# A change to a kernel

A Trainium2 kernel in Tile for eight cores. Each change is traced through the code before it is run; then its result is given, and at the end why.

## The inputs

From the reference program:

~~~python
kernel_name = 'mk_prb_d1_jaxref_r4_a8c214'
_drawn_inputs = setup_float32
def setup_float32(seed: int=0):
    np.random.seed(seed)
    _w = jnp.asarray
    def _L0_attn_setup():
        import jax, jax.numpy as jnp
        import numpy as np
        LAMBDA_0 = 1.0
        EPS = 1e-06
        key = jax.random.key(0)
        ks = jax.random.split(key, 5)
        B, T, D, H = (4, 512, 256, 128)
        x = jax.random.normal(ks[0], (B, T, D), dtype=jnp.float32)
        Wq = jax.random.normal(ks[1], (H, D), dtype=jnp.float32) * D ** (-0.5)
        Wk = jax.random.normal(ks[2], (H, D), dtype=jnp.float32) * D ** (-0.5)
        Wv = jax.random.normal(ks[3], (H, D), dtype=jnp.float32) * D ** (-0.5)
        Wo = jax.random.normal(ks[4], (D, H), dtype=jnp.float32) * H ** (-0.5)
        bq = jnp.zeros((H,), jnp.float32)
        bk = jnp.zeros((H,), jnp.float32)
        bv = jnp.zeros((H,), jnp.float32)
        bo = jnp.zeros((D,), jnp.float32)
        return {'x': x, 'Wq': Wq, 'bq': bq, 'Wk': Wk, 'bk': bk, 'Wv': Wv, 'bv': bv, 'Wo': Wo, 'bo': bo}
    _L0_attn_in = _L0_attn_setup()
    def _L0_ffn_setup():
        import jax, jax.numpy as jnp
        import numpy as np
        IN_DIM = 256
        OUT_DIM = 256
        NUM_EXPERTS = 8
        TOP_K = 2
        key = jax.random.key(0)
        ks = jax.random.split(key, 5)
        s = 1.0 / np.sqrt(IN_DIM)
        x = jax.random.normal(ks[0], (4, 512, IN_DIM), dtype=jnp.float32)
        Wg = jax.random.uniform(ks[1], (IN_DIM, NUM_EXPERTS), jnp.float32, -s, s)
        bg = jnp.zeros((NUM_EXPERTS,), jnp.float32)
        We = jax.random.uniform(ks[2], (NUM_EXPERTS, OUT_DIM, IN_DIM), jnp.float32, -s, s)
        be = jax.random.uniform(ks[3], (NUM_EXPERTS, OUT_DIM), jnp.float32, -s, s)
        return {'x': x, 'Wg': Wg, 'bg': bg, 'We': We, 'be': be}
    _L0_ffn_in = _L0_ffn_setup()
    _d = {'L0_attn_x': _L0_attn_in['x'], 'L0_attn_Wq': _L0_attn_in['Wq'], 'L0_attn_bq': _L0_attn_in['bq'], 'L0_attn_Wk': _L0_attn_in['Wk'], 'L0_attn_bk': _L0_attn_in['bk'], 'L0_attn_Wv': _L0_attn_in['Wv'], 'L0_attn_bv': _L0_attn_in['bv'], 'L0_attn_Wo': _L0_attn_in['Wo'], 'L0_attn_bo': _L0_attn_in['bo'], 'L0_ffn_Wg': _L0_ffn_in['Wg'], 'L0_ffn_bg': _L0_ffn_in['bg'], 'L0_ffn_We': _L0_ffn_in['We'], 'L0_ffn_be': _L0_ffn_in['be']}
    _x0 = _d['L0_attn_x']
    _d['L0_attn_x'] = jax.random.normal(jax.random.fold_in(jax.random.key(0), 1), (4, 2048, 256), dtype=_x0.dtype)
    del _x0
    return _d
def setup_float32(seed=0):
    import zlib
    import numpy as np
    out = dict(_drawn_inputs(seed))
    spreads = {'L0_attn_bq': (0.0, 0.1),
     'L0_attn_bk': (0.0, 0.1),
     'L0_attn_bv': (0.0, 0.1),
     'L0_attn_bo': (0.0, 2.0),
     'L0_ffn_bg': (0.0, 2.0)}
    factors = {'L0_ffn_Wg': 8.0, 'L0_ffn_We': 8.0, 'L0_ffn_be': 191.986}
    for name, (base, spread) in spreads.items():
        noise = np.random.default_rng([zlib.crc32(name.encode()), seed]).standard_normal(out[name].shape)
        drawn = base * np.exp(spread * noise) if base else spread * noise
        out[name] = jnp.asarray(drawn.astype(out[name].dtype))
    for name, factor in factors.items():
        out[name] = (out[name] * factor).astype(out[name].dtype)
    return out
def setup_inputs():
    return {k: jnp.asarray(v).astype(jnp.bfloat16) for k, v in setup_float32(0).items()}
~~~

## The kernel

This version passes the check below.

~~~python
from concourse import mybir, bass
from concourse.libnrt import PhysicalAddress
from concourse.masks import make_identity, make_upper_triangular
from concourse.replica_groups import logical_to_physical_core_id, get_dma_mask_from_physical
import numpy as np
BF = mybir.dt.bfloat16
FH = mybir.dt.float16
F32 = mybir.dt.float32
U32 = mybir.dt.uint32
AL = mybir.AluOpType
AF = mybir.ActivationFunctionType
AX = mybir.AxisListType
E = mybir.EngineType
NT = 8
PIECES = [(0, 2), (2, 4), (4, 6), (6, 7), (7, 8)]
NPIECE = len(PIECES)
NS_STEPS = 5
S_MAX = 64.0
GROUPS = [(0, 2, 9, 7.2), (2, 5, 6, 3.0), (5, 8, 5, 1.9)]
WARM = 8
RES_MAX = 4e-4
TR_TOL = 0.15
ROB_S, ROB_NS = 2048.0, 8
ROB_A, ROB_K = 130.0, 46
T_SEQ = ["s0", "f3", "s1", "p0", "f2", "s2", "p1", "f2", "s0", "f2", "s1", "f2", "s0", "f2", "s1", "f2", "s0", "f2", "s2", "f2",
         "s0", "f2", "s1", "f2", "s0", "f2", "s2", "f2", "s0", "s0", "s1", "s2", "f12", "z0", "z1", "z2", "f2", "g6", "z3", "f2"]
def input_shard_spec():
    return {"L0_attn_x": (("core_a", "core_b"), "hbm", None),
            "L0_ffn_We": (("core_a", "core_b", "hbm"), None, None)}
def cheb_roots(K, a, b):
    k = np.arange(K)
    lam = (a + b) / 2 + (b - a) / 2 * np.cos(np.pi * (2 * k + 1) / (2 * K))
    last = max(lam)
    order, rem = [], [v for v in lam if v != last]
    gx = np.linspace(a, b, 400)
    cur = np.ones(400)
    while rem:
        best = min(rem, key=lambda l: np.max(np.abs(cur * (1 - gx / l))))
        rem.remove(best)
        order.append(best)
        cur = cur * (1 - gx / best)
    return [float(v) for v in order + [last]]
def ns_schedule(b, steps):
    c = 2.0 / (1.0 + b)
    lo = c
    scs = []
    for _ in range(steps):
        lo2 = 1 - (1 - lo) ** 2
        sc = 2.0 / (lo2 + 1.0)
        scs.append(sc)
        lo = lo2 * sc
    return c, scs
def kernel(tc, ins, outs):
    nc = tc.nc
    V, A, G, T = nc.vector, nc.scalar, nc.gpsimd, nc.tensor
    out = outs[0]
    x = ins["L0_attn_x"]
    xv = x[:, :, :].rearrange("b (n p) d -> p (b n) d", p=128)
    outv = out[:, :, :].rearrange("b (h n p) d -> (b h) p n d", h=2, p=128)
    gT_dram = nc.dram_tensor("gT_scratch", [8, NT * 128], FH)
    gams = [cheb_roots(K, 1.0, hi) for _, _, K, hi in GROUPS]
    c_ns, scs = ns_schedule(S_MAX, NS_STEPS)
    X0 = 512.0
    from contextlib import ExitStack
    with ExitStack() as es:
        P = es.enter_context(tc.sbuf_pool(name="sb", bufs=1))
        PN = es.enter_context(tc.psum_pool(name="pn", bufs=4))
        PW = es.enter_context(tc.psum_pool(name="pw", bufs=4))
        def sb(shape, dt, name):
            return P.tile(shape, dt, name=name)
        def pn(name, dt=F32, n=512):
            return PN.tile([128, n], dt, name=name, tag="n")
        def pw(name, dt=F32, n=512):
            return PW.tile([128, n], dt, name=name, tag="w")
        recv = sb([128, 8, NT, 256], BF, "recv")
        srecv = sb([128, 128], FH, "srecv")
        mrecv = sb([128, 256], BF, "mrecv")
        weT = sb([128, 8, 512], BF, "weT")
        osb = sb([128, NT, 256], BF, "osb")
        V.memset(srecv[:], 0.0)
        V.memset(mrecv[:], 0.0)
        cc = es.enter_context(tc.collective(
            replica_groups=[list(range(8))], shared_outs=[recv[:], srecv[:], mrecv[:], weT[:]], sems=3 + 2 * NPIECE))
        x_sb = sb([128, NT, 256], BF, "x_sb")
        wnat = sb([128, 3, 256], BF, "wnat")
        wo = sb([128, 2, 128], BF, "wo")
        brow = sb([128, 2, 128], BF, "brow")
        bv = sb([128, 1], BF, "bv")
        wg = sb([128, 2, 8], BF, "wg")
        bgb = sb([128, 8], BF, "bgb")
        be = sb([8, 256], BF, "be")
        beb = sb([128, 256], FH, "beb")
        bvo = sb([128, 256], FH, "bvo")
        gT = sb([128, NT, 128], FH, "gT")
        bo8 = sb([8, 256], BF, "bo8")
        we = sb([128, 2, 256], BF, "we")
        V.memset(brow[:], 0.0)
        A.preload_act_table_set("natural_log_exp_and_others")
        for i in range(4):
            nc.sync.dma_start(out=x_sb[:, 2 * i:2 * i + 2, :], in_=xv[:, 2 * i:2 * i + 2, :])
            if i == 1:
                nc.sync.dma_start(out=wnat[:, 0, :], in_=ins["L0_attn_Wk"][:, :])
        nc.sync.dma_start(out=brow[0:1, 0, :], in_=ins["L0_attn_bk"][:].unsqueeze(0))
        nc.sync.dma_start(out=wg[:], in_=ins["L0_ffn_Wg"][:, :].rearrange("(a p) e -> p a e", p=128))
        nc.sync.dma_start(out=bgb[:], in_=ins["L0_ffn_bg"][:].unsqueeze(0).to_broadcast([128, 8]))
        nc.sync.dma_start(out=wnat[:, 1, :], in_=ins["L0_attn_Wq"][:, :])
        nc.sync.dma_start(out=wo[:], in_=ins["L0_attn_Wo"][:, :].rearrange("(a p) h -> p a h", p=128))
        nc.sync.dma_start(out=wnat[:, 2, :], in_=ins["L0_attn_Wv"][:, :])
        nc.sync.dma_start(out=we[:], in_=ins["L0_ffn_We"][0, :, :].rearrange("(a p) i -> p a i", p=128))
        nc.sync.dma_start(out=brow[0:1, 1, :], in_=ins["L0_attn_bq"][:].unsqueeze(0))
        nc.sync.dma_start(out=bv[:], in_=ins["L0_attn_bv"][:].unsqueeze(1))
        nc.sync.dma_start(out=be[:], in_=ins["L0_ffn_be"][:, :])
        nc.sync.dma_start(out=bo8[:], in_=ins["L0_attn_bo"][:].unsqueeze(0).to_broadcast([8, 256]))
        warm = sb([128, 512], FH, "warm")
        acc = sb([128, 4], F32, "acc")
        lim = sb([1, 2, 4], F32, "lim")
        G.memset(acc[:], 0.0)
        G.memset(lim[:, 0, :], -1.0)
        G.memset(lim[:, 1, :], RES_MAX)
        G.memset(lim[:, 0, 3:4], 128.0 - TR_TOL)
        G.memset(lim[:, 1, 3:4], 128.0 + TR_TOL)
        ones32 = sb([128, 1], F32, "ones32")
        G.memset(ones32[:], 1.0)
        junk = sb([128, 3, 128], FH, "junk")
        junk2 = sb([128, 128], FH, "junk2")
        oks = sb([1, 2, 4], F32, "oks")
        okf = sb([1, 1], F32, "okf")
        oku = sb([1, 1], U32, "oku")
        ys7 = sb([128, 128], FH, "ys7")
        V.memset(warm[:], 0.0)
        epst = sb([128, 2], F32, "epst")
        V.memset(epst[:, 0:1], 1e-5)
        V.memset(epst[:, 1:2], 1e-19)
        ident = sb([128, 128], FH, "ident")
        make_identity(nc, ident[:])
        identb = sb([128, 128], BF, "identb")
        make_identity(nc, identb[:])
        ones = sb([128, 128], FH, "ones")
        V.memset(ones[:], 1.0)
        V.memset(beb[:], 0.0)
        V.memset(bvo[:], 0.0)
        V.memset(gT[:], 0.0)
        triu = sb([128, 128], FH, "triu")
        make_upper_triangular(nc, triu[:], val=1.0, diag=True)
        iota8 = sb([128, 8], F32, "iota8")
        G.iota(iota8[:], pattern=[[1, 8]], base=0, channel_multiplier=0, allow_small_or_imprecise_dtypes=True)
        im2 = sb([128, 128], FH, "im2")
        ix0 = sb([128, 128], FH, "ix0")
        idg = [sb([128, 128], FH, "idg%d" % gi) for gi in range(3)]
        scaled = [(im2[:], -2.0), (ix0[:], X0)]
        i1g, ig = [], []
        for gi, gam in enumerate(gams):
            i1g.append(sb([128, 128], FH, "i1g%d" % gi))
            ig.append(sb([128, len(gam), 128], FH, "ig%d" % gi))
            scaled.append((i1g[gi][:], 1.0 - gam[0]))
            scaled += [(ig[gi][:, k, :], gam[0] - gam[k]) for k in range(1, len(gam) - 1)]
        scaled += [(idg[gi][:], 1.0 / gam[0]) for gi, gam in enumerate(gams)]
        for i, (t, f) in enumerate(scaled):
            A.mul(t, ident[:], f) if i < 5 else G.tensor_scalar(t, ident[:], f, None, AL.mult)
        def bc(t, n, m=128):
            return t.unsqueeze(1).to_broadcast([128, n, m])
        def fl(t):
            return t.rearrange("p n t -> p (n t)")
        st = sb([128, NT, 6], F32, "st")
        mv = sb([128, NT, 2], F32, "mv")
        rstd = sb([128, NT], F32, "rstd")
        xn = sb([128, NT, 256], FH, "xn")
        xnT = sb([128, 2, NT, 128], FH, "xnT")
        wkT = sb([128, 2, 128], FH, "wkT")
        wqT = sb([128, 2, 128], FH, "wqT")
        wvoT = sb([128, 2, 256], FH, "wvoT")
        woT = sb([128, 256], BF, "woT")
        weM = sb([128, 2, 256], BF, "weM")
        q_ = sb([128, NT, 128], FH, "q_")
        u = sb([128, NT, 128], FH, "u")
        scr = sb([128, 4, 128], BF, "scr")
        ss = sb([128, NT], F32, "ss")
        kn = sb([128, NT], F32, "kn")
        rn = sb([128, NT], F32, "rn")
        vws = sb([128, NT, 256], BF, "vws")
        s_ = sb([128, NT], F32, "s_")
        ssum = sb([128, 128], FH, "ssum")
        b4 = sb([128, 128], FH, "b4")
        lg = sb([128, NT, 8], F32, "lg")
        with tc.manual_schedule(engines={E.PE, E.Activation, E.DVE}):
            pwm = pn("pwm")
            pk = [pn("pk0"), pn("pk1")]
            psum_s = pn("ps_s")
            def dummy(n):
                for _ in range(n):
                    T.matmul(pwm[:], lhsT=warm[:, 0:128], rhs=warm[:], start=True, stop=True)
            def stats(n):
                V.bn_stats(st[:, n, :], x_sb[:, n, :])
            def aggr(n):
                V.bn_aggr(mv[:, n, :], st[:, n, :])
            def rs(n0):
                A.activation(rstd[:, n0:n0 + 2], mv[:, n0:n0 + 2, 1], AF.Ln, bias=epst[:, 0:1], scale=1.0)
                A.activation(rstd[:, n0:n0 + 2], rstd[:, n0:n0 + 2], AF.Exp, scale=-0.5)
            def norm(n):
                V.tensor_scalar(xn[:, n, :], x_sb[:, n, :], mv[:, n, 0:1], rstd[:, n:n + 1], AL.subtract, AL.mult)
            def xtr(n0, eng):
                pt = pw("pt", FH, 1024)
                for i in range(2):
                    for c in range(2):
                        T.transpose(pt[:, (c * 2 + i) * 128:(c * 2 + i + 1) * 128], xn[:, n0 + i, c * 128:(c + 1) * 128], ident[:])
                (A.copy if eng is A else V.tensor_copy)(xnT[:, :, n0:n0 + 2, :], pt[:, 0:512].rearrange("p (c n t) -> p c n t", c=2, n=2))
            def kproj(n0):
                for n in (n0, n0 + 1):
                    for c in range(2):
                        T.matmul(pk[n // 4][:, (n % 4) * 128:(n % 4 + 1) * 128], lhsT=xnT[:, c, n, :], rhs=wkT[:, c, :], start=False, stop=(c == 1 and n % 4 == 3))
            def kbias(g):
                T.matmul(pk[g][:], lhsT=ones[:], rhs=brow[:, 0:1, :].to_broadcast([128, 4, 128]), start=True, stop=False)
            def pks(n):
                return pk[n // 4][:, (n % 4) * 128:(n % 4 + 1) * 128]
            def ksq(n, eng):
                if eng is A:
                    A.activation(scr[:, n % 4, :], pks(n), AF.Square, accum_out=ss[:, n:n + 1])
                else:
                    V.scalar_tensor_tensor(scr[:, n % 4, :], pks(n), 1.0, pks(n), AL.mult, AL.mult, accum_out=ss[:, n:n + 1])
            def knorm(g):
                sl = slice(4 * g, 4 * g + 4)
                A.activation(kn[:, sl], ss[:, sl], AF.Ln, bias=epst[:, 1:2], scale=1.0)
                A.activation(kn[:, sl], kn[:, sl], AF.Exp, scale=0.5)
            def krec(g):
                sl = slice(4 * g, 4 * g + 4)
                V.tensor_scalar(kn[:, sl], kn[:, sl], 1e-6, None, AL.add)
                V.reciprocal(rn[:, sl], kn[:, sl])
            def umul(n, eng):
                if eng is A:
                    A.mul(u[:, n, :], pks(n), rn[:, n:n + 1])
                else:
                    V.tensor_scalar(u[:, n, :], pks(n), rn[:, n:n + 1], None, AL.mult)
            def wetr():
                pt = pw("pte", BF, 1024)
                for c in range(2):
                    for a in range(2):
                        o = (c * 2 + a) * 128
                        T.transpose(pt[:, o:o + 128], we[:, a, c * 128:(c + 1) * 128], identb[:])
                return pt
            def utu(n, dst, first, last):
                T.matmul(dst[:, 0:128], lhsT=u[:, n, :], rhs=u[:, n, :], start=(n == first), stop=(n == last))
            def qproj(g):
                pq = pw("pq")
                T.matmul(pq[:], lhsT=ones[:], rhs=brow[:, 1:2, :].to_broadcast([128, 4, 128]), start=True, stop=False)
                for n in range(4 * g, 4 * g + 4):
                    for c in range(2):
                        T.matmul(pq[:, (n % 4) * 128:(n % 4 + 1) * 128], lhsT=xnT[:, c, n, :], rhs=wqT[:, c, :], start=False, stop=(c == 1 and n == 4 * g + 3))
                return pq
            def qev(g, pq):
                A.copy(fl(q_[:, 4 * g:4 * g + 4]), pq[:])
            def sdot(n):
                V.scalar_tensor_tensor(scr[:, n % 4, :], u[:, n, :], 1.0, q_[:, n, :], AL.mult, AL.mult, accum_out=s_[:, n:n + 1])
            def smul(g):
                sl = slice(4 * g, 4 * g + 4)
                V.tensor_tensor(s_[:, sl], s_[:, sl], kn[:, sl], AL.mult)
            def vproj(i, eng):
                pv = pw("pv")
                T.matmul(pv[:], lhsT=ones[:], rhs=bvo[:].unsqueeze(1).to_broadcast([128, 2, 256]), start=True, stop=False)
                for n in (2 * i, 2 * i + 1):
                    for c in range(2):
                        T.matmul(pv[:, (n % 2) * 256:(n % 2 + 1) * 256], lhsT=xnT[:, c, n, :], rhs=wvoT[:, c, :], start=False, stop=(c == 1 and n % 2 == 1))
                return pv
            def vev(i, pv):
                A.mul(vws[:, 2 * i, :], pv[:, 0:256], s_[:, 2 * i:2 * i + 1])
                V.tensor_scalar(vws[:, 2 * i + 1, :], pv[:, 256:512], s_[:, 2 * i + 1:2 * i + 2], None, AL.mult)
            mx = sb([128, NT, 8], F32, "mx")
            mi = sb([128, NT, 8], U32, "mi")
            mif = sb([128, NT, 2], F32, "mif")
            lg2 = sb([128, NT, 8], F32, "lg2")
            sel = sb([128, NT, 8], F32, "sel")
            sel2 = sb([128, NT, 8], F32, "sel2")
            ex = sb([128, NT, 8], F32, "ex")
            gs = sb([128, NT], F32, "gs")
            gate = sb([128, NT, 8], FH, "gate")
            dummy(WARM)
            stats(0)
            stats(1)
            stats(2)
            aggr(0)
            aggr(1)
            rs(0)
            stats(3)
            stats(4)
            aggr(2)
            aggr(3)
            rs(2)
            ptk = pw("ptk", BF, 1024)
            for c in range(2):
                T.transpose(ptk[:, c * 128:(c + 1) * 128], wnat[:, 0, c * 128:(c + 1) * 128], identb[:])
            norm(0)
            norm(1)
            V.tensor_copy(fl(wkT[:]), ptk[:, 0:256])
            xtr(0, A)
            kbias(0)
            kbias(1)
            stats(5)
            norm(2)
            norm(3)
            aggr(4)
            aggr(5)
            rs(4)
            xtr(2, A)
            kproj(0)
            dummy(2)
            stats(6)
            stats(7)
            aggr(6)
            aggr(7)
            rs(6)
            norm(4)
            norm(5)
            kproj(2)
            ptq = pw("ptq", BF, 1024)
            for c in range(2):
                T.transpose(ptq[:, c * 128:(c + 1) * 128], wnat[:, 1, c * 128:(c + 1) * 128], identb[:])
                T.transpose(ptq[:, (2 + c) * 128:(3 + c) * 128], wo[:, c, :], identb[:])
            norm(6)
            norm(7)
            ksq(0, A)
            ksq(1, A)
            xtr(4, A)
            pe_ = wetr()
            V.tensor_copy(fl(wqT[:]), ptq[:, 0:256])
            V.tensor_copy(woT[:], ptq[:, 256:512])
            ksq(2, A)
            ksq(3, A)
            knorm(0)
            xtr(6, V)
            kproj(4)
            pvo = pw("pvo")
            for c in range(2):
                T.matmul(pvo[:, c * 256:(c + 1) * 256], lhsT=wnat[:, 2, c * 128:(c + 1) * 128], rhs=woT[:], start=True, stop=True)
            kproj(6)
            pb = pn("pb")
            T.matmul(pb[0:1, 0:256], lhsT=bv[:], rhs=woT[:], start=True, stop=True)
            pl = pw("pl")
            for n in range(NT):
                for c in range(2):
                    T.matmul(pl[:, n * 8:(n + 1) * 8], lhsT=xnT[:, c, n, :], rhs=wg[:, c, :], start=(n == 0 and c == 0), stop=(n == NT - 1 and c == 1))
            V.tensor_copy(fl(weM[:]), pe_[:, 0:512])
            krec(0)
            for n in range(4):
                umul(n, V)
            for n in range(4, NT):
                ksq(n, A)
            knorm(1)
            V.tensor_tensor(lg[:], pl[:, 0:64].rearrange("p (n e) -> p n e", e=8), bc(bgb[:], NT, 8), AL.add)
            for n in range(4):
                V.max(mx[:, n, :], lg[:, n, :])
            qproj0 = qproj(0)
            for n in range(4):
                utu(n, psum_s, 0, NT - 1)
            dummy(1)
            krec(1)
            umul(4, V)
            umul(5, V)
            umul(6, A)
            umul(7, A)
            A.copy(fl(wvoT[:]), pvo[:])
            A.copy(bvo[0:1, :], pb[0:1, 0:256])
            qev(0, qproj0)
            qproj1 = qproj(1)
            for n in range(4, NT):
                utu(n, psum_s, 0, NT - 1)
            for n in range(4, NT):
                V.max(mx[:, n, :], lg[:, n, :])
            V.tensor_copy(ssum[:], psum_s[:, 0:128])
            V.tensor_tensor(lg2[:], lg[:], mx[:, :, 0:1].to_broadcast([128, NT, 8]), AL.subtract)
            for n in range(NT):
                V.max_index(mi[:, n, :], mx[:, n, :], lg[:, n, :])
            pu = pn("pu")
            for n in range(4):
                utu(n, pu, 0, 3)
            i8 = iota8[:].unsqueeze(1).to_broadcast([128, NT, 8])
            A.activation(ex[:], lg2[:], AF.Exp)
            A.copy(b4[:], pu[:, 0:128])
            qev(1, qproj1)
            v0 = vproj(0, A)
            v1 = vproj(1, A)
            V.tensor_copy(mif[:], mi[:, :, 0:2])
            for n in range(4):
                sdot(n)
            V.tensor_tensor(sel[:], i8, mif[:, :, 0:1].to_broadcast([128, NT, 8]), AL.is_equal)
            V.tensor_tensor(sel2[:], i8, mif[:, :, 1:2].to_broadcast([128, NT, 8]), AL.is_equal)
            smul(0)
        def half_send(dst, src, sem):
            for arm in tc.SwitchCoreId([E.Pool], n=128):
                pr = arm.logical ^ 1
                d = PhysicalAddress.from_phys(logical_to_physical_core_id(pr, arm.node_id_4), node_id=arm.node_id_4)
                if arm.logical % 2 == 0:
                    mask = get_dma_mask_from_physical(arm.pa.phys, d.phys)
                    cc.remote_dma(dst, src, remote_sem=sem, pid=d.pnc, routing_id=d.rid, dma_engine_mask=mask)
                else:
                    mask = get_dma_mask_from_physical(d.phys, arm.pa.phys)
                    cc.wait_inc(sem, bin(mask).count("1"), acquire=[dst])
        cc.remote_dma_broadcast_einops(weT[:], weM[:].rearrange("p c o -> p (c o)"), remote_sem=cc.sems[2 + 2 * NPIECE], repeat="R p f -> S p R f")
        cc.wait_inc(cc.sems[2 + 2 * NPIECE], 16, acquire=[weT[:]])
        half_send(srecv[:], ssum[:], cc.sems[0])
        uT = sb([128, NT, 128], FH, "uT")
        qT = sb([128, NT, 128], FH, "qT")
        YT = sb([128, NT, 128], FH, "YT")
        YQY = sb([128, NT, 2, 128], FH, "YQY")
        Am = sb([128, NT, 128], FH, "Am")
        XT = sb([128, NT, 128], FH, "XT")
        scT = sb([128, NT, 128], FH, "scT")
        Z = sb([128, NT, 128], FH, "Z")
        sbase = sb([128, 2, 128], FH, "sbase")
        msum = sb([128, 256], BF, "msum")
        mpf = sb([128, NT, 256], F32, "mpf")
        mpre = sb([128, NT, 256], BF, "mpre")
        gB = sb([128, 8, NT * 128], FH, "gB")
        xgs, pfs = {}, {}
        PB = {n: n0 for n0, n1 in PIECES for n in range(n0, n1)}
        def tr8(src):
            pt = pw("ptu", FH, 1024)
            for n in range(NT):
                T.transpose(pt[:, n * 128:(n + 1) * 128], src[:, n, :], ident[:])
            return pt
        def gating(n, eng):
            xgs[n] = P.tile([128, 2, 8, 128], FH, name="xg", tag="xg", bufs=8)
            for c in range(2):
                eng.tensor_tensor(xgs[n][:, c], xnT[:, c, n, :].unsqueeze(1).to_broadcast([128, 8, 128]), gB[:, :, n * 128:(n + 1) * 128], AL.mult)
        def pfo(n):
            return pfs[PB[n]][:, (n - PB[n]) * 256:(n - PB[n] + 1) * 256]
        def ffn_steps(n):
            if PB[n] == n:
                pfs[n] = pw("pf")
            T.matmul(pfo(n), lhsT=gT[:, n, :], rhs=beb[:], start=(PB[n] == n), stop=False)
            yield
            for c in range(2):
                for e in range(8):
                    T.matmul(pfo(n), lhsT=xgs[n][:, c, e, :], rhs=weT[:, e, c * 256:(c + 1) * 256], start=False, stop=False)
                    yield
            done.append(n)
        done = []
        def all_ffn(tiles):
            for n in tiles:
                yield from ffn_steps(n)
        def fill(it, m):
            for _ in range(m):
                if next(it, 1) is not None:
                    return
        def local_out(n):
            T.matmul(pfo(n), lhsT=scT[:, n, :], rhs=vws[:, n, :], start=False, stop=False)
            T.matmul(pfo(n), lhsT=qT[:, n, :], rhs=mpre[:, n, :] if n else mrecv[:], start=False, stop=(PB.get(n + 1) != PB[n]))
        def zpair(i):
            pz = pn("pz")
            for j in range(2):
                n = 2 * i + j
                T.matmul(pz[:, j * 256:(j + 1) * 256], lhsT=XT[:, n, :], rhs=YQY[:, n, :, :].rearrange("p a t -> p (a t)"), start=(j == 0), stop=(j == 1))
            return pz
        def zev(i, pz):
            pzv = pz[:].rearrange("p (n a t) -> p n a t", n=2, a=2)
            A.copy(Z[:, 2 * i:2 * i + 2, :], pzv[:, :, 1, :])
            V.tensor_tensor(scT[:, 2 * i:2 * i + 2, :], pzv[:, :, 0, :], bc(triu[:], 2), AL.mult)
        def robust():
            c0, sc = ns_schedule(ROB_S, ROB_NS)
            gam = cheb_roots(ROB_K, 1.0, ROB_A)
            def t32(name, bufs=1, n=4):
                return P.tile([128, n, 128], F32, name=name, tag=name, bufs=bufs)
            id32 = t32("id32", n=1)
            V.tensor_copy(id32[:, 0, :], ident[:])
            for g in range(2):
                n0 = 4 * g
                ps = pn("rS")
                T.matmul(ps[:], lhsT=ident[:], rhs=bc(sbase[:, g, :], 4), start=True, stop=False)
                for c in range(3):
                    T.matmul(ps[:, (c + 1) * 128:512], lhsT=u[:, n0 + c, :], rhs=bc(u[:, n0 + c, :], 3 - c), start=False, stop=(c == 2))
                Y = t32("rY", 2)
                V.tensor_scalar(fl(Y[:]), ps[:], c0, None, AL.mult)
                X = t32("rX", 2)
                V.scalar_tensor_tensor(X[:], Y[:], -0.5, bc(id32[:, 0, :], 4), AL.mult, AL.add)
                V.tensor_scalar(fl(X[:]), fl(X[:]), 2.0 * c0 * sc[0], None, AL.mult)
                for k in range(ROB_NS):
                    if k:
                        px = pn("rpx")
                        for j in range(4):
                            T.matmul(px[:, j * 128:(j + 1) * 128], lhsT=Y[:, j, :], rhs=X[:, j, :], start=(j == 0), stop=(j == 3))
                        X2 = t32("rX", 2)
                        V.scalar_tensor_tensor(fl(X2[:]), px[:], -0.5, fl(X[:]), AL.mult, AL.add)
                        V.tensor_scalar(fl(X2[:]), fl(X2[:]), 2.0 * sc[k], None, AL.mult)
                        X = X2
                    if k < ROB_NS - 1:
                        py = pn("rpy")
                        for j in range(4):
                            T.matmul(py[:, j * 128:(j + 1) * 128], lhsT=Y[:, j, :], rhs=Y[:, j, :], start=(j == 0), stop=(j == 3))
                        Y2 = t32("rY", 2)
                        V.scalar_tensor_tensor(fl(Y2[:]), py[:], -0.5, fl(Y[:]), AL.mult, AL.add)
                        V.tensor_scalar(fl(Y2[:]), fl(Y2[:]), 2.0 * sc[k], None, AL.mult)
                        Y = Y2
                uT32 = t32("ruT")
                V.tensor_copy(fl(uT32[:]), fl(uT[:, n0:n0 + 4, :]))
                YT32 = t32("rYT")
                p = pn("rp")
                for j in range(4):
                    T.matmul(p[:, j * 128:(j + 1) * 128], lhsT=X[:, j, :], rhs=uT32[:, j, :], start=(j == 0), stop=(j == 3))
                V.tensor_copy(fl(YT32[:]), p[:])
                A.copy(fl(YT[:, n0:n0 + 4, :]), fl(YT32[:]))
                p = pn("rp")
                for j in range(4):
                    T.matmul(p[:, j * 128:(j + 1) * 128], lhsT=uT32[:, j, :], rhs=X[:, j, :], start=(j == 0), stop=(j == 3))
                A.copy(YQY[:, n0:n0 + 4, 1, :], p[:].rearrange("p (n t) -> p n t", n=4))
                p = pn("rp")
                for j in range(4):
                    T.matmul(p[:, j * 128:(j + 1) * 128], lhsT=YT[:, n0 + j, :], rhs=qT[:, n0 + j, :], start=(j == 0), stop=(j == 3))
                A.copy(YQY[:, n0:n0 + 4, 0, :], p[:].rearrange("p (n t) -> p n t", n=4))
                A32 = t32("rA")
                p = pn("rp")
                for j in range(4):
                    T.matmul(p[:, j * 128:(j + 1) * 128], lhsT=uT32[:, j, :], rhs=YT32[:, j, :], start=(j == 0), stop=(j == 3))
                V.tensor_tensor(A32[:], p[:].rearrange("p (n t) -> p n t", n=4), bc(id32[:, 0, :], 4), AL.add)
                R = t32("rR", 2)
                V.tensor_scalar(R[:], bc(id32[:, 0, :], 4), 1.0 / gam[0], None, AL.mult)
                X32 = t32("rXT")
                V.tensor_copy(fl(X32[:]), fl(R[:]))
                for k in range(1, ROB_K):
                    p = pn("rp")
                    for j in range(4):
                        T.matmul(p[:, j * 128:(j + 1) * 128], lhsT=A32[:, j, :], rhs=R[:, j, :], start=(j == 0), stop=(j == 3))
                    R2 = t32("rR", 2)
                    V.scalar_tensor_tensor(fl(R2[:]), fl(R[:]), gam[k - 1], p[:], AL.mult, AL.subtract)
                    V.scalar_tensor_tensor(R2[:], R2[:], 1.0 / gam[k], bc(triu[:], 4), AL.mult, AL.mult)
                    R = R2
                    V.tensor_tensor(fl(X32[:]), fl(X32[:]), fl(R[:]), AL.add)
                V.tensor_copy(fl(XT[:, n0:n0 + 4, :]), fl(X32[:]))
                for i in (2 * g, 2 * g + 1):
                    zev(i, zpair(i))
            pm = pn("rpm")
            for n in range(NT):
                T.matmul(pm[:, 0:256], lhsT=Z[:, n, :], rhs=vws[:, n, :], start=(n == 0), stop=(n == NT - 1))
            A.copy(msum[:], pm[:, 0:256])
        with tc.manual_schedule(engines={E.PE, E.Activation, E.DVE}):
            V.tensor_tensor(sbase[:, 0, :], srecv[:], ident[:], AL.add)
            V.tensor_tensor(sbase[:, 1, :], sbase[:, 0, :], b4[:], AL.add)
            V.tensor_tensor(sel[:], sel[:], sel2[:], AL.add)
            v2 = vproj(2, A)
            Xs, Ys, pss = [], [], []
            for g in range(2):
                ps = pn("psS")
                T.matmul(ps[:], lhsT=ident[:], rhs=bc(sbase[:, g, :], 4), start=True, stop=False)
                for c in range(3):
                    T.matmul(ps[:, (c + 1) * 128:512], lhsT=u[:, 4 * g + c, :], rhs=bc(u[:, 4 * g + c, :], 3 - c), start=False, stop=(c == 2))
                pss.append(ps)
            V.tensor_tensor(ex[:], ex[:], sel[:], AL.mult)
            V.tensor_reduce(gs[:], ex[:], AX.X, AL.add)
            V.reciprocal(gs[:], gs[:])
            V.tensor_tensor(gate[:], ex[:], gs[:].unsqueeze(2).to_broadcast([128, NT, 8]), AL.mult)
            pgt = pn("pgt", FH, 1024)
            for n in range(NT):
                T.transpose(pgt[0:8, n * 128:(n + 1) * 128], gate[:, n, :], ident[:])
            vev(0, v0)
            for g in range(2):
                Y = P.tile([128, 4, 128], FH, name="Y%d" % g, tag="Y%d" % g, bufs=2)
                A.activation(fl(Y[:]), pss[g][:], AF.Copy, scale=c_ns)
                Ys.append(Y)
            A.copy(ys7[:], Ys[1][:, 3, :])
            V.tensor_copy(fl(gT[0:8]), pgt[0:8, :])
            for g in range(2):
                X = P.tile([128, 4, 128], FH, name="X%d" % g, tag="X%d" % g, bufs=2)
                V.scalar_tensor_tensor(X[:], Ys[g][:], -0.5 * X0, bc(ix0[:], 4), AL.mult, AL.add)
                Xs.append(X)
            ptu = tr8(u)
            pscale = c_ns / X0
            for k in range(NS_STEPS):
                for g in range(2):
                    X, Y = Xs[g], Ys[g]
                    if k < NS_STEPS - 1:
                        py = pn("py")
                        T.matmul(py[:], lhsT=im2[:], rhs=fl(Y[:]), start=True, stop=False)
                        for j in range(4):
                            T.matmul(py[:, j * 128:(j + 1) * 128], lhsT=Y[:, j, :], rhs=Y[:, j, :], start=False, stop=(j == 3))
                        Y2 = P.tile([128, 4, 128], FH, name="Y%d" % g, tag="Y%d" % g, bufs=2)
                        A.activation(fl(Y2[:]), py[:], AF.Copy, scale=-scs[k])
                        Ys[g] = Y2
                    if k > 0:
                        px = pn("px")
                        for j in range(4):
                            T.matmul(px[:, j * 128:(j + 1) * 128], lhsT=Y[:, j, :], rhs=X[:, j, :], start=(j == 0), stop=(j == 3))
                        X2 = P.tile([128, 4, 128], FH, name="X%d" % g, tag="X%d" % g, bufs=2)
                        V.scalar_tensor_tensor(fl(X2[:]), px[:], -0.5, fl(X[:]), AL.mult, AL.add)
                        Xs[g] = X2
                if k == 0:
                    vev(1, v1)
                    for n in range(4, NT):
                        sdot(n)
                    smul(1)
                    nc.sync.dma_start(out=gT_dram[:, :], in_=fl(gT[0:8]))
                    for i in range(4):
                        nc.sync.dma_start(out=gB[:, :, i * 256:(i + 1) * 256],
                                          in_=gT_dram[:, i * 256:(i + 1) * 256].unsqueeze(0).to_broadcast([128, 8, 256]))
                    V.tensor_tensor(beb[0:8, :], be[:], bo8[:], AL.add)
                    for n in (0, 2, 3, 4, 5):
                        gating(n, G)
                if k == 1:
                    A.copy(fl(uT[:]), ptu[:])
                    vev(2, v2)
                    v3 = vproj(3, A)
                if k == 2:
                    vev(3, v3)
                    ptq2 = tr8(q_)
                if k == 3:
                    A.copy(fl(qT[:]), ptq2[:])
                pscale *= 2.0 * scs[k]
            V.scalar_tensor_tensor(junk2[:], Xs[1][:, 3, :], pscale / c_ns, ys7[:], AL.mult, AL.mult, accum_out=acc[:, 3:4])
            gating(1, V)
            ff = all_ffn(range(NT))
            Rs = {}
            fill(ff, 4)
            for g in range(2):
                X = Xs[g]
                py = pn("pyt")
                for j in range(4):
                    T.matmul(py[:, j * 128:(j + 1) * 128], lhsT=X[:, j, :], rhs=uT[:, 4 * g + j, :], start=(j == 0), stop=(j == 3))
                A.activation(fl(YT[:, 4 * g:4 * g + 4, :]), py[:], AF.Copy, scale=pscale)
                fill(ff, 3)
            for gi, (c0, c1, K, hi) in enumerate(GROUPS):
                m = c1 - c0
                gam = gams[gi]
                pa = pn("pa")
                T.matmul(pa[:, 0:m * 128], lhsT=ident[:], rhs=bc(i1g[gi][:], m), start=True, stop=False)
                for j in range(m):
                    T.matmul(pa[:, j * 128:(j + 1) * 128], lhsT=uT[:, c0 + j, :], rhs=YT[:, c0 + j, :], start=False, stop=(j == m - 1))
                R = P.tile([128, m, 128], FH, name="R%d" % gi, tag="R%d" % gi, bufs=5)
                V.scalar_tensor_tensor(R[:], pa[:, 0:m * 128].rearrange("p (n t) -> p n t", n=m), -1.0 / (gam[0] * gam[1]), bc(triu[:], m), AL.mult, AL.mult)
                Rs[gi] = R
                A.copy(fl(Am[:, c0:c1, :]), pa[:, 0:m * 128])
            yq = []
            for g in range(2):
                p1 = pw("p1")
                for j in range(4):
                    T.matmul(p1[:, j * 128:(j + 1) * 128], lhsT=uT[:, 4 * g + j, :], rhs=Xs[g][:, j, :], start=(j == 0), stop=(j == 3))
                yq.append(lambda g=g, p1=p1: A.activation(YQY[:, 4 * g:4 * g + 4, 1, :], p1[:].rearrange("p (n t) -> p n t", n=4), AF.Copy, scale=pscale))
            def p2mm(g):
                p2 = pn("p2")
                for j in range(4):
                    n = 4 * g + j
                    T.matmul(p2[:, j * 128:(j + 1) * 128], lhsT=YT[:, n, :], rhs=qT[:, n, :], start=(j == 0), stop=(j == 3))
                yq.append(lambda: A.copy(YQY[:, 4 * g:4 * g + 4, 0, :], p2[:].rearrange("p (n t) -> p n t", n=4)))
            kk = [1, 1, 1]
            def step(gi):
                c0, c1, K, hi = GROUPS[gi]
                m = c1 - c0
                gam = gams[gi]
                R = Rs[gi]
                k = kk[gi]
                kk[gi] += 1
                if k < K - 1:
                    pr = pn("pr")
                    T.matmul(pr[:, 0:m * 128], lhsT=ig[gi][:, k, :], rhs=fl(R[:]), start=True, stop=False)
                    for j in range(m):
                        T.matmul(pr[:, j * 128:(j + 1) * 128], lhsT=Am[:, c0 + j, :], rhs=R[:, j, :], start=False, stop=(j == m - 1))
                    R2 = P.tile([128, m, 128], FH, name="R%d" % gi, tag="R%d" % gi, bufs=5)
                    V.scalar_tensor_tensor(R2[:], pr[:, 0:m * 128].rearrange("p (n t) -> p n t", n=m), -1.0 / gam[k + 1], bc(triu[:], m), AL.mult, AL.mult)
                    Rs[gi] = R2
                    if k == K - 2:
                        A.activation(junk[:, 0:m, :], R2[:], AF.Square, accum_out=acc[:, gi:gi + 1])
                V.tensor_tensor(XT[:, c0:c1, :], bc(idg[gi][:], m) if k == 1 else XT[:, c0:c1, :], R[:], AL.add)
            for yv in yq[:2]:
                yv()
            for ev in T_SEQ:
                op, i = ev[0], int(ev[1:])
                if op == "s":
                    step(i)
                elif op == "f":
                    fill(ff, i)
                elif op == "p":
                    p2mm(i)
                    yq[2 + i]()
                elif op == "g":
                    gating(i, V)
                else:
                    zev(i, zpair(i))
            pm = pn("pm")
            for n in range(NT):
                T.matmul(pm[:, 0:256], lhsT=Z[:, n, :], rhs=vws[:, n, :], start=(n == 0), stop=(n == NT - 1))
            A.copy(msum[:], pm[:, 0:256])
            pc = pn("pc")
            T.matmul(pc[0:1, 0:4], lhsT=ones32[:], rhs=acc[:], start=True, stop=True)
            V.tensor_tensor(oks[:, 0, :], pc[0:1, 0:4], lim[:, 0, :], AL.is_ge)
            V.tensor_tensor(oks[:, 1, :], pc[0:1, 0:4], lim[:, 1, :], AL.is_le)
            V.tensor_reduce(okf[:], oks[:].rearrange("p a b -> p (a b)"), AX.X, AL.min)
            V.tensor_copy(oku[:], okf[:])
        ok = nc.values_load(oku[0:1, 0:1], engines=[E.PE, E.Activation, E.DVE], min_val=0, max_val=1,
                            skip_runtime_bounds_check_because="the value is a minimum of comparison results")
        with tc.If(ok == 0):
            robust()
        half_send(mrecv[:], msum[:], cc.sems[1])
        def sources(par):
            return [r for r in range(1, 8) if r % 2 == par]
        def total(par):
            n = 0
            for r in sources(par):
                n += bin(get_dma_mask_from_physical(logical_to_physical_core_id(r, 0), logical_to_physical_core_id(0, 0))).count("1")
            return n
        def collect(p, par):
            n0, n1 = PIECES[p]
            cc.wait_inc(cc.sems[2 + 2 * p + par], total(par), acquire=[recv[:, r, n0:n1] for r in sources(par)])
            f = 2 - par
            for n in range(n0, n1):
                nc.sync.dma_start(out=outv[f:8:2][:, :, n].rearrange("r p d -> p r d"), in_=recv[:, f:8:2, n])
        order = [[(p, 0), (p, 1)] for p in range(NPIECE)]
        with tc.manual_schedule(engines={E.PE, E.Activation, E.DVE}):
            pmms = []
            for i in range(4):
                pmm = pn("pmm")
                for n in (2 * i, 2 * i + 1):
                    if n < NT - 1:
                        T.matmul(pmm[:, (n % 2) * 256:(n % 2 + 1) * 256], lhsT=Z[:, n, :], rhs=vws[:, n, :], start=True, stop=True)
                pmms.append(pmm)
            def prefix(n):
                d = pmms[(n - 1) // 2][:, ((n - 1) % 2) * 256:((n - 1) % 2 + 1) * 256]
                V.tensor_tensor(mpf[:, n, :], d, mrecv[:] if n == 1 else mpf[:, n - 1, :], AL.add)
                A.copy(mpre[:, n, :], mpf[:, n, :])
            prefix(1)
            prefix(2)
            prefix(3)
            for p, (n0, n1) in enumerate(PIECES):
                while n1 - 1 not in done:
                    fill(ff, 1)
                if p == 0:
                    fill(ff, 12)
                for n in range(n0, n1):
                    local_out(n)
                pb_ = pfs[PB[n0]]
                V.tensor_tensor(fl(osb[:, n0:n1]), pb_[:, 0:256 * (n1 - n0)], fl(x_sb[:, n0:n1]), AL.add)
                if p == 0:
                    for n in (4, 5, 6, 7):
                        prefix(n)
                    gating(7, V)
                for arm in tc.SwitchCoreId([E.Pool, E.SP], n=128):
                    rank = arm.logical % 8
                    if rank:
                        d = PhysicalAddress.from_phys(logical_to_physical_core_id(arm.logical - rank, arm.node_id_4), node_id=arm.node_id_4)
                        mask = get_dma_mask_from_physical(arm.pa.phys, d.phys)
                        cc.remote_dma(recv[:, rank, n0:n1], osb[:, n0:n1], remote_sem=cc.sems[2 + 2 * p + rank % 2], pid=d.pnc, routing_id=d.rid, dma_engine_mask=mask)
                    else:
                        for pp, par in order[p]:
                            collect(pp, par)
                nc.gpsimd.dma_start(out=outv[0][:, n0:n1], in_=osb[:, n0:n1])
~~~

## The check

Each version is built for the chip and then run in the instruction-level simulator with its race detector on. The run must end, and the outputs must be finite and agree with the reference within bounds. A version can fail by a data race, a semaphore race, a deadlock, NaN or inf, wrong values, a read of memory that it has not written, or a refusal by the build. The simulator fills memory that was never written with NaN and refuses most reads of bytes that still belong to an earlier tile. Tile gives a tile its slot at its first write; tiles of one tag take their slots in the order in which the code first writes them, while other ready work may be reordered; a deadlock over slots is found when the kernel is built.

## Change 1, to the kernel above

~~~diff
--- before.py
+++ after.py
@@ -20,8 +20,8 @@
 WARM = 8
 RES_MAX = 4e-4
 TR_TOL = 0.15
-ROB_S, ROB_NS = 2048.0, 8
-ROB_A, ROB_K = 130.0, 46
+ROB_S, ROB_NS = 2048.0, 15
+ROB_A, ROB_K = 130.0, 64
 T_SEQ = ["s0", "f3", "s1", "p0", "f2", "s2", "p1", "f2", "s0", "f2", "s1", "f2", "s0", "f2", "s1", "f2", "s0", "f2", "s2", "f2",
          "s0", "f2", "s1", "f2", "s0", "f2", "s2", "f2", "s0", "s0", "s1", "s2", "f12", "z0", "z1", "z2", "f2", "g6", "z3", "f2"]
 def input_shard_spec():
@@ -116,7 +116,7 @@
         lim = sb([1, 2, 4], F32, "lim")
         G.memset(acc[:], 0.0)
         G.memset(lim[:, 0, :], -1.0)
-        G.memset(lim[:, 1, :], RES_MAX)
+        G.memset(lim[:, 1, :], -1.0)
         G.memset(lim[:, 0, 3:4], 128.0 - TR_TOL)
         G.memset(lim[:, 1, 3:4], 128.0 + TR_TOL)
         ones32 = sb([128, 1], F32, "ones32")
@@ -417,7 +417,7 @@
                 T.transpose(pt[:, n * 128:(n + 1) * 128], src[:, n, :], ident[:])
             return pt
         def gating(n, eng):
-            xgs[n] = P.tile([128, 2, 8, 128], FH, name="xg", tag="xg", bufs=8)
+            xgs[n] = P.tile([128, 2, 8, 128], FH, name="xg", tag="xg", bufs=5)
             for c in range(2):
                 eng.tensor_tensor(xgs[n][:, c], xnT[:, c, n, :].unsqueeze(1).to_broadcast([128, 8, 128]), gB[:, :, n * 128:(n + 1) * 128], AL.mult)
         def pfo(n):
@@ -454,77 +454,64 @@
             A.copy(Z[:, 2 * i:2 * i + 2, :], pzv[:, :, 1, :])
             V.tensor_tensor(scT[:, 2 * i:2 * i + 2, :], pzv[:, :, 0, :], bc(triu[:], 2), AL.mult)
         def robust():
-            c0, sc = ns_schedule(ROB_S, ROB_NS)
-            gam = cheb_roots(ROB_K, 1.0, ROB_A)
-            def t32(name, bufs=1, n=4):
-                return P.tile([128, n, 128], F32, name=name, tag=name, bufs=bufs)
-            id32 = t32("id32", n=1)
-            V.tensor_copy(id32[:, 0, :], ident[:])
-            for g in range(2):
-                n0 = 4 * g
+            c0 = 2.0 / (1.0 + ROB_S)
+            al = 4.0 / (ROB_A ** 0.5 + 1.0) ** 2
+            bt = ((ROB_A ** 0.5 - 1.0) / (ROB_A ** 0.5 + 1.0)) ** 2
+            H = range(2)
+            def t32(name, n=4):
+                return [P.tile([128, n, 128], F32, name="%s%d" % (name, g)) for g in H]
+            def quad(name, lhs, rhs):
+                p = pn(name)
+                for j in range(4):
+                    T.matmul(p[:, j * 128:(j + 1) * 128], lhsT=lhs[:, j, :], rhs=rhs[:, j, :], start=(j == 0), stop=(j == 3))
+                return p
+            def v4(p):
+                return p[:].rearrange("p (n t) -> p n t", n=4)
+            id32 = P.tile([128, 128], F32, name="id32")
+            V.tensor_copy(id32[:], ident[:])
+            spare = [mpf[:, 2 * i:2 * i + 2, :].rearrange("p a (b t) -> p (a b) t", b=2) for i in range(4)]
+            Y, X, B = spare[0:2], t32("rX"), spare[2:4]
+            for g in H:
                 ps = pn("rS")
                 T.matmul(ps[:], lhsT=ident[:], rhs=bc(sbase[:, g, :], 4), start=True, stop=False)
                 for c in range(3):
-                    T.matmul(ps[:, (c + 1) * 128:512], lhsT=u[:, n0 + c, :], rhs=bc(u[:, n0 + c, :], 3 - c), start=False, stop=(c == 2))
-                Y = t32("rY", 2)
-                V.tensor_scalar(fl(Y[:]), ps[:], c0, None, AL.mult)
-                X = t32("rX", 2)
-                V.scalar_tensor_tensor(X[:], Y[:], -0.5, bc(id32[:, 0, :], 4), AL.mult, AL.add)
-                V.tensor_scalar(fl(X[:]), fl(X[:]), 2.0 * c0 * sc[0], None, AL.mult)
-                for k in range(ROB_NS):
-                    if k:
-                        px = pn("rpx")
-                        for j in range(4):
-                            T.matmul(px[:, j * 128:(j + 1) * 128], lhsT=Y[:, j, :], rhs=X[:, j, :], start=(j == 0), stop=(j == 3))
-                        X2 = t32("rX", 2)
-                        V.scalar_tensor_tensor(fl(X2[:]), px[:], -0.5, fl(X[:]), AL.mult, AL.add)
-                        V.tensor_scalar(fl(X2[:]), fl(X2[:]), 2.0 * sc[k], None, AL.mult)
-                        X = X2
-                    if k < ROB_NS - 1:
-                        py = pn("rpy")
-                        for j in range(4):
-                            T.matmul(py[:, j * 128:(j + 1) * 128], lhsT=Y[:, j, :], rhs=Y[:, j, :], start=(j == 0), stop=(j == 3))
-                        Y2 = t32("rY", 2)
-                        V.scalar_tensor_tensor(fl(Y2[:]), py[:], -0.5, fl(Y[:]), AL.mult, AL.add)
-                        V.tensor_scalar(fl(Y2[:]), fl(Y2[:]), 2.0 * sc[k], None, AL.mult)
-                        Y = Y2
-                uT32 = t32("ruT")
-                V.tensor_copy(fl(uT32[:]), fl(uT[:, n0:n0 + 4, :]))
-                YT32 = t32("rYT")
-                p = pn("rp")
-                for j in range(4):
-                    T.matmul(p[:, j * 128:(j + 1) * 128], lhsT=X[:, j, :], rhs=uT32[:, j, :], start=(j == 0), stop=(j == 3))
-                V.tensor_copy(fl(YT32[:]), p[:])
-                A.copy(fl(YT[:, n0:n0 + 4, :]), fl(YT32[:]))
-                p = pn("rp")
-                for j in range(4):
-                    T.matmul(p[:, j * 128:(j + 1) * 128], lhsT=uT32[:, j, :], rhs=X[:, j, :], start=(j == 0), stop=(j == 3))
-                A.copy(YQY[:, n0:n0 + 4, 1, :], p[:].rearrange("p (n t) -> p n t", n=4))
-                p = pn("rp")
-                for j in range(4):
-                    T.matmul(p[:, j * 128:(j + 1) * 128], lhsT=YT[:, n0 + j, :], rhs=qT[:, n0 + j, :], start=(j == 0), stop=(j == 3))
-                A.copy(YQY[:, n0:n0 + 4, 0, :], p[:].rearrange("p (n t) -> p n t", n=4))
-                A32 = t32("rA")
-                p = pn("rp")
-                for j in range(4):
-                    T.matmul(p[:, j * 128:(j + 1) * 128], lhsT=uT32[:, j, :], rhs=YT32[:, j, :], start=(j == 0), stop=(j == 3))
-                V.tensor_tensor(A32[:], p[:].rearrange("p (n t) -> p n t", n=4), bc(id32[:, 0, :], 4), AL.add)
-                R = t32("rR", 2)
-                V.tensor_scalar(R[:], bc(id32[:, 0, :], 4), 1.0 / gam[0], None, AL.mult)
-                X32 = t32("rXT")
-                V.tensor_copy(fl(X32[:]), fl(R[:]))
-                for k in range(1, ROB_K):
-                    p = pn("rp")
-                    for j in range(4):
-                        T.matmul(p[:, j * 128:(j + 1) * 128], lhsT=A32[:, j, :], rhs=R[:, j, :], start=(j == 0), stop=(j == 3))
-                    R2 = t32("rR", 2)
-                    V.scalar_tensor_tensor(fl(R2[:]), fl(R[:]), gam[k - 1], p[:], AL.mult, AL.subtract)
-                    V.scalar_tensor_tensor(R2[:], R2[:], 1.0 / gam[k], bc(triu[:], 4), AL.mult, AL.mult)
-                    R = R2
-                    V.tensor_tensor(fl(X32[:]), fl(X32[:]), fl(R[:]), AL.add)
-                V.tensor_copy(fl(XT[:, n0:n0 + 4, :]), fl(X32[:]))
-                for i in (2 * g, 2 * g + 1):
-                    zev(i, zpair(i))
+                    T.matmul(ps[:, (c + 1) * 128:512], lhsT=u[:, 4 * g + c, :], rhs=bc(u[:, 4 * g + c, :], 3 - c), start=False, stop=(c == 2))
+                V.tensor_scalar(fl(Y[g][:]), ps[:], c0, None, AL.mult)
+                V.tensor_scalar(X[g][:], bc(id32[:], 4), c0, None, AL.mult)
+            with tc.For_i(0, ROB_NS, 1):
+                for g in H:
+                    px = quad("rpx", Y[g], X[g])
+                    py = quad("rpy", Y[g], Y[g])
+                    V.scalar_tensor_tensor(fl(X[g][:]), fl(X[g][:]), 2.0, px[:], AL.mult, AL.subtract)
+                    V.scalar_tensor_tensor(fl(Y[g][:]), fl(Y[g][:]), 2.0, py[:], AL.mult, AL.subtract)
+            D, R, Q = t32("rD"), t32("rR"), Y
+            for g in H:
+                n0 = 4 * g
+                V.tensor_copy(fl(R[g][:]), fl(uT[:, n0:n0 + 4, :]))
+                p = quad("rp", X[g], R[g])
+                V.tensor_copy(fl(D[g][:]), p[:])
+                A.copy(fl(YT[:, n0:n0 + 4, :]), fl(D[g][:]))
+                p = quad("rp", R[g], X[g])
+                A.copy(YQY[:, n0:n0 + 4, 1, :], v4(p))
+                p = quad("rp", YT[:, n0:n0 + 4], qT[:, n0:n0 + 4])
+                A.copy(YQY[:, n0:n0 + 4, 0, :], v4(p))
+                p = quad("rp", R[g], D[g])
+                V.tensor_tensor(B[g][:], v4(p), bc(id32[:], 4), AL.add)
+                V.memset(X[g][:], 0.0)
+                V.memset(D[g][:], 0.0)
+                V.tensor_copy(R[g][:], bc(id32[:], 4))
+            with tc.For_i(0, ROB_K, 1):
+                for g in H:
+                    V.tensor_scalar(Q[g][:], R[g][:], al, None, AL.mult)
+                    V.scalar_tensor_tensor(D[g][:], D[g][:], bt, Q[g][:], AL.mult, AL.add)
+                    V.tensor_tensor(X[g][:], X[g][:], D[g][:], AL.add)
+                    p = quad("rp", B[g], D[g])
+                    V.tensor_tensor(Q[g][:], v4(p), bc(triu[:], 4), AL.mult)
+                    V.tensor_tensor(R[g][:], R[g][:], Q[g][:], AL.subtract)
+            for g in H:
+                V.tensor_copy(fl(XT[:, 4 * g:4 * g + 4, :]), fl(X[g][:]))
+            for i in range(4):
+                zev(i, zpair(i))
             pm = pn("rpm")
             for n in range(NT):
                 T.matmul(pm[:, 0:256], lhsT=Z[:, n, :], rhs=vws[:, n, :], start=(n == 0), stop=(n == NT - 1))
@@ -680,7 +667,7 @@
             V.tensor_tensor(oks[:, 1, :], pc[0:1, 0:4], lim[:, 1, :], AL.is_le)
             V.tensor_reduce(okf[:], oks[:].rearrange("p a b -> p (a b)"), AX.X, AL.min)
             V.tensor_copy(oku[:], okf[:])
-        ok = nc.values_load(oku[0:1, 0:1], engines=[E.PE, E.Activation, E.DVE], min_val=0, max_val=1,
+        ok = nc.values_load(oku[0:1, 0:1], min_val=0, max_val=1,
                             skip_runtime_bounds_check_because="the value is a minimum of comparison results")
         with tc.If(ok == 0):
             robust()
~~~

### Trace

1. The diff in order.
   - Constants: `ROB_NS` 8→15, `ROB_K` 46→64.
   - `lim[:, 1, :]` is filled with -1.0 instead of `RES_MAX`; column 3 is still overwritten.
   - Tag `xg`: `bufs=8` becomes `bufs=5`, for tiles of 2·8·128 fp16 = 4096 bytes per partition.
   - `robust()` is rewritten: Newton inverse and momentum iteration in two `tc.For_i` loops, over `spare` views of `mpf`, new tiles rX0/1, rD0/1, rR0/1, id32, and PSUM tag `n`.
   - `values_load` loses its `engines=` list.

2. The upper limit. `acc[:, 0:3]` holds sums of squares, so the column totals in `pc` are at least 0. `AL.is_le` against -1.0 gives 0 for columns 0 to 2. The minimum in `okf` is 0, `oku` is 0, and `tc.If(ok == 0)` is always taken. The memset order on `lim` is kept: the whole row first, then `3:4`. This forces the fallback but does not by itself spoil a value if the fallback is right.

3. The `xg` pool: which tiles take the five slots? Writers in code order: `for n in (0, 2, 3, 4, 5): gating(n, G)` at k == 0, then `gating(1, V)` after the Newton loop, then `g6` in `T_SEQ`, then `gating(7, V)`. Tiles 0, 2, 3, 4, 5 fill slots 1 to 5. Tile 1 is the sixth first write and needs a release. With eight buffers no tile ever waited.

4. Which release can come first? The only readers are in `ffn_steps`, and `ff = all_ffn(range(NT))` takes tiles in order 0, 1, 2, ... Tile 2 is read only after tile 1 has been consumed, so tile 1 can get a slot only from tile 0. Tile 0 is released after its last matmul. `ffn_steps(0)` issues one bias matmul and 16 expert matmuls, each followed by a `yield`: 17 fill steps.

5. How many of the 17 stand on PE before PE next needs something from V behind `gating(1, V)`? After `gating(1, V)` come `fill(ff, 4)`, then for g = 0 and 1 a `pyt` quad and `fill(ff, 3)`. That is 4 + 3 + 3 = 10 steps: the bias, c = 0 e = 0..7, and c = 1 e = 0. Seven matmuls, `xgs[0][:, 1, 1..7]`, remain unissued.

6. What does PE have next? Three `pa` groups (inputs `uT`, `YT`, `i1g`), then the two `p1` quads: none is a fill step. Then `T_SEQ[0] = "s0"`, which calls `step(0)`: `T.matmul(pr[:, 0:m * 128], lhsT=ig[gi][:, k, :], rhs=fl(R[:]), ...)`. Here `kk[0]` is 1 and K is 9, so the branch `k < K - 1` runs. `R` is `Rs[0]`, written by `V.scalar_tensor_tensor(R[:], pa[...] ...)` in the GROUPS loop.

7. Where is that V instruction relative to `gating(1, V)`? Later on V: `gating(1, V)` is written before `ff` is even created, and the GROUPS loop follows. The block is `tc.manual_schedule(engines={E.PE, E.Activation, E.DVE})`, which the code uses to set the interleaving by hand, so V and PE follow written order. The Trainium skill gives VectorE a strict FIFO queue and lets TensorE pull only LDWEIGHTS ahead, never MATMULs, so the chip cannot pass a blocked instruction either.

8. The cycle, then: V's `gating(1)` waits for the slot of xg tile 0; that slot waits for PE matmuls 11 to 17 of `ffn_steps(0)`; the next of these come with `"f3"`, after `"s0"` on PE; the `s0` matmul waits for V's `R`; that write is behind `gating(1)` on V. Could another branch break it? `"f3"` would reach only 13 of 17, and it too is behind `s0`. Activation writes `Am` and `YQY` but frees no xg slot. Pool's five gatings are done and hold their slots. Nothing breaks it.

9. Could six slots have hidden this, that is, is the count of writers right? The G tuple has five members, 0, 2, 3, 4, 5; tile 1 makes six live before tile 0 ends. Five is one short. For `g6` the release is not in question: the `f` steps before it far exceed 17. `gating(7, V)` comes after `while n1 - 1 not in done` for piece 0, which finishes tiles 0 and 1. Only tile 1 is trapped.

10. Remaining places, the `robust()` arithmetic. With c0 = 2/2049, the smallest eigenvalue 1 starts near 1/1024; 15 doublings of `X = 2X - YX`, `Y = 2Y - Y²` give a factor 32768, enough to converge. Both `px` and `py` are formed before either in-place write, so the old `Y` is used in both. The momentum loop has rate sqrt(bt) = 10.4/12.4 ≈ 0.84, and 0.84^64 is about 1e-5. `D` is copied to `YT` and used for `B` before its memset. These look sound.

11. Are the `spare` reads initialised? `Y` is written from `ps` before the loop, `B` (`spare[2:4]`) before the second loop, and `Q` aliases `Y` after its last use and is written first in each trip. `prefix` later rewrites `mpf` from tile 1 on and reads only entries it has written. No unwritten read. `V.tensor_scalar(X[g][:], bc(id32[:], 4), ...)` reads id32 after its copy from `ident`.

12. Space. Old fallback: 0.5 + 4 + 4 + 2 + 2 + 2 + 4 + 2 = 20.5 KiB. New: six 2 KiB tiles plus 0.5 = 12.5 KiB. With xg 12 KiB smaller the total falls, so no refusal for space. PSUM tag `n` still has four slots, and in each loop body `px`, `py` or `rp` is consumed at once.

13. `values_load` on every engine suits a `For_i`, whose back edge synchronises all engines. Its Pool and SP readers take `oku` after its V write, as tracked by the dependency machinery. No entry of `cc.sems` is reused.

14. Weighing. The forced fallback looks numerically fine and fits, but it lies after the point where the schedule stops. The xg cut leaves V and PE waiting on each other on every run, given the fixed order of the manual block, and such a slot cycle is found at build. The one doubt is whether the manual block might still let PE's ready fill matmuls pass `s0`. The forecast is a deadlock over the sixth `xg` tile.

Verdict before the run: it deadlocks (chance of passing: 8 in 100).

### Result

The version deadlocked.

~~~text
concourse.bass_interp.DeadlockException: Deadlock detected!
Tile xg_851 (needed by I-852, InstTensorTensor from kernel.py::422) is waiting for a slot of tag 'xg' (without tag= or offset=, a tile's tag is its name) of pool 'sb' (bufs=5); all of that tag's slots are held by xg_710, xg_713, xg_716, xg_719, xg_722.
If the tiles on a line above must be live at the same time, raise bufs= for their tag or give some of them another tag.
Core 0, ins I-853, InstTensorTensor from kernel.py::422 deadlocked waiting for instruction I-852, InstTensorTensor from kernel.py::422 to start in instruction I-853
Core 0, ins I-882, InstTensorScalarPtr from kernel.py::611 deadlocked waiting for instruction I-853, InstTensorTensor from kernel.py::422 to start in instruction I-882
Core 0, ins I-883, InstTensorCopy from kernel.py::613 deadlocked waiting for instruction I-882, InstTensorScalarPtr from kernel.py::611 to complete in instruction I-883
Core 0, ins I-890, InstTensorScalarPtr from kernel.py::611 deadlocked waiting for instruction I-882, InstTensorScalarPtr from kernel.py::611 to start in instruction I-890
Core 0, ins I-891, InstTensorCopy from kernel.py::613 deadlocked waiting for instruction I-890, InstTensorScalarPtr from kernel.py::611 to complete in instruction I-891
Core 0, ins I-891, InstTensorCopy from kernel.py::613 deadlocked waiting for instruction I-883, InstTensorCopy from kernel.py::613 to start in instruction I-891
Core 0, ins I-898, InstTensorScalarPtr from kernel.py::611 deadlocked waiting for instruction I-890, InstTensorScalarPtr from kernel.py::611 to start in instruction I-898
Core 0, ins I-899, InstTensorCopy from kernel.py::613 deadlocked waiting for instruction I-891, InstTensorCopy from kernel.py::613 to start in instruction I-899
Core 0, ins I-910, InstActivation from kernels/kernel.
~~~

## Why change 1 failed

Another version passed the same check. Against the failing version:

~~~diff
--- before.py
+++ after.py
@@ -417,7 +417,7 @@
                 T.transpose(pt[:, n * 128:(n + 1) * 128], src[:, n, :], ident[:])
             return pt
         def gating(n, eng):
-            xgs[n] = P.tile([128, 2, 8, 128], FH, name="xg", tag="xg", bufs=5)
+            xgs[n] = P.tile([128, 2, 8, 128], FH, name="xg", tag="xg", bufs=6)
             for c in range(2):
                 eng.tensor_tensor(xgs[n][:, c], xnT[:, c, n, :].unsqueeze(1).to_broadcast([128, 8, 128]), gB[:, :, n * 128:(n + 1) * 128], AL.mult)
         def pfo(n):
~~~

The change cuts the `xg` tag to `bufs=5`, and six tiles must be live at once.

`for n in (0, 2, 3, 4, 5): gating(n, G)` fills all five slots. `gating(1, V)` then makes the sixth first write. `all_ffn(range(NT))` reads tiles in rising order, so the only slot that can free first is tile 0's, after its 16 expert matmuls (17 fill steps with the bias).

PE is given `fill(ff, 4)` and twice `fill(ff, 3)`, 10 steps. The next fill, `"f3"`, stands behind `"s0"`. That step's matmul reads `R`, which V writes from `pa`, after `gating(1, V)` in V's hand-set order. So V waits for the slot, the slot for PE, and PE for V.

The message prints V's side: I-852 needs `xg_851`, five tiles hold the slots, I-853 waits for I-852, and I-882 (line 611, which by the diff's line numbers is the `R` write of the GROUPS loop) waits for I-853. The printed part does not reach the PE link, which comes from the code.

The deciding rule, that a tile takes its slot at its first write and waits for a release, is in the check's text and in the message. `bufs=6` gives tile 1 its own slot and cures the cycle. Tile 6 then reuses tile 0's slot, long since read. The earlier `bufs=8` gave each of the eight tiles a slot.

On a chip. The build stops while the instructions are being ordered, so no program exists and nothing reaches a chip.

The trace in hindsight. The forecast was right. Steps 4 to 8 decided it: 10 fill steps issued against the 17 that release tile 0, with `"s0"` ahead of the next fill.

Step 9 slips in two places. It measures `g6` against "far exceed 17", which is true of the steps but the wrong bar: with five slots tile 6 is the seventh first write and needs tile 1 released too, at 34 steps; 10 + 41 = 51 were issued before it. It also says the `while` for piece 0 "finishes tiles 0 and 1", but both were finished by then and that loop takes no trip. Tiles 0 and 1 would not have been enough there either: with five slots tile 7 is the eighth first write and needs tile 2 released as well, which the 51 steps (three times 17) had just covered. Its conclusion, "Only tile 1 is trapped", stands.

Step 14's doubt about PE passing `s0` is settled by the deadlock. The rewritten fallback, cleared in steps 10 to 13, stands unchanged in the passing version.

To carry over. When `bufs` of a tag is cut in a hand-ordered block, count the tiles first written before the earliest release, and check that the reads behind that release do not wait on work queued behind the blocked write.
